# A change to a kernel

A Trainium2 kernel in Tile for eight cores. Each change is traced through the code before it is run; then its result is given, and at the end why.

## The inputs

From the reference program:

~~~python
kernel_name = 'mk_decoder_preln_d1_seqx_r4_e6a87b'
~~~

The reference program's inputs, by name, type and shape, before any split over the cores:

~~~text
x: bfloat16 [4, 512, 512]
ctx_2048: bfloat16 [4, 512, 512]
L0_attn_Wk: bfloat16 [512, 512]
L0_attn_Wv: bfloat16 [512, 512]
L0_attn_Wr: bfloat16 [512, 512]
L0_attn_Wo: bfloat16 [512, 512]
L0_attn_tm_k: bfloat16 [1, 1, 512]
L0_attn_tm_v: bfloat16 [1, 1, 512]
L0_attn_tm_r: bfloat16 [1, 1, 512]
L0_attn_time_decay: bfloat16 [512]
L0_attn_time_first: bfloat16 [512]
L0_attn_ln_g: bfloat16 [512]
L0_attn_ln_b: bfloat16 [512]
L0_xattn_w: bfloat16 [512]
L0_xattn_u: bfloat16 [512]
L0_ffn_gate_w: bfloat16 [1408, 512]
L0_ffn_up_w: bfloat16 [1408, 512]
L0_ffn_down_w: bfloat16 [512, 1408]
L0_ffn_gate_s: bfloat16 [1408]
L0_ffn_up_s: bfloat16 [1408]
L0_ffn_down_s: bfloat16 [512]
~~~

## The kernel

This version passes the check below.

~~~python
import numpy as np
from concourse import mybir
import concourse.bass as bass
from concourse import masks
A = mybir.AluOpType
F = mybir.ActivationFunctionType
F32 = mybir.dt.float32
BF = mybir.dt.bfloat16
GROUPS = [list(range(8))]
P, C, T, NJ, H = 128, 4, 256, 11, 128
IS, IH, HS = 176, 88, 64
EPS = 1e-5
BIG = 1.0e38
SHIFT = 20.0
def input_shard_spec():
    tok = (("core_a", "core_b"), "hbm", None)
    every = ("core_a", "core_b", "hbm")
    return {"x": tok, "ctx_2048": tok, "L0_ffn_gate_w": (every, None), "L0_ffn_up_w": (every, None),
            "L0_ffn_down_w": (every, None), "L0_ffn_gate_s": (every,), "L0_ffn_up_s": (every,),
            "L0_ffn_down_s": (every,)}
def kernel(tc, ins, outs):
    nc = tc.nc
    ve, sc, gp, pe, sp = nc.vector, nc.scalar, nc.gpsimd, nc.tensor, nc.sync
    table = np.zeros((8, P, 4), np.float32)
    for r in range(8):
        odd = float(r % 2)
        table[r, :, 0] = odd
        table[r, :, 1] = 1.0 - odd
        table[r, :, 2] = (odd - 1.0) * BIG
    table = nc.inline_tensor(table, name="parity_table")
    iota = nc.inline_tensor(np.tile(np.concatenate([np.arange(T), np.arange(H - 1, -1, -1)]).astype(np.float32), (P, 1)), name="step_table")
    with tc.sbuf_pool(name="sb", bufs=1) as sb, \
            tc.psum_pool(name="bk", bufs=5) as bkp, tc.psum_pool(name="tp", bufs=2) as tpp, tc.psum_pool(name="jk", bufs=1) as jkp, \
            tc.manual_schedule():
        shared = {"y2": "kb", "rd2": "rd", "e1": "d1", "e1v": "d2", "x2": "s1", "z3": "kbu",
                  "k2": "PL", "xc3": "xc1", "sq3": "sq1", "hdn": "nWk", "sg": "nWv", "ev": "xx", "dgc": "nWr", "rowmax": "mn", "junk2": "rl", "G": "xmWr", "lnd": "nWv2",
                  "or10": "tWk", "or11": "tWv"}
        def bank(shape=(P, C, H), dt=F32):
            return bkp.tile(list(shape), dt, name="bk", tag="bk")
        def tp(shape, dt):
            return tpp.tile(list(shape), dt, name="tp", tag="tp")
        def st(shape, dt, name, tag=None):
            return sb.tile(list(shape), dt, name=name, tag=tag or shared.get(name, name))
        hsl = [slice(0, H), slice(H, T)]
        jkw = st([P, 512], BF, "jkw")
        jk = jkp.tile([P, 512], F32, name="jk")
        gp.memset(jkw[:], 0.0)
        def keep_warm(n):
            for _ in range(n):
                pe.matmul(jk[:], jkw[:, 0:P], jkw[:], start=True, stop=True)
        def exchange(dst, src):
            with tc.collective(replica_groups=GROUPS, shared_outs=[dst[:]], sems=1) as cc:
                n = cc.remote_dma_broadcast_einops(dst[:], src, remote_sem=cc.sems[0], repeat="R p f -> S p R f")
                cc.wait_inc(cc.sems[0], n, acquire=[dst[:]])
        xt = st([P, 2, 512], BF, "xt")
        xv = ins["x"][0].rearrange("(a p) d -> a p d", p=P)
        wn = {n: st([P, C, 512], BF, "n" + n) for n in ("Wk", "Wv", "Wr", "Wo")}
        def wload(n):
            sp.dma_start(out=wn[n][:], in_=ins["L0_attn_" + n].rearrange("(m p) d -> p m d", p=P))
        pr1 = st([12, P], BF, "pr1")
        names = ("L0_attn_time_first", "L0_attn_ln_g", "L0_attn_ln_b", "L0_xattn_w", "L0_xattn_u")
        pr2 = st([4 * len(names), P], BF, "pr2")
        pr3 = st([4, IH], BF, "pr3")
        pr4 = st([1, HS], BF, "pr4")
        col = {n.split("_", 1)[1]: 4 * i for i, n in enumerate(names)}
        def pload(eng, i):
            eng.dma_start(out=pr2[4 * i:4 * i + 4, :], in_=ins[names[i]].rearrange("(c p) -> c p", p=P))
        par = st([P, 4], F32, "par")
        steps = st([P, T + H], F32, "steps")
        rsteps = steps[:, T:T + H]
        ct = st([P, 2, 512], BF, "ct")
        gsn = st([IH, 2, 512], BF, "gsn")
        usn = st([IH, 2, 512], BF, "usn")
        dsn = st([HS, NJ * P], BF, "dsn")
        sp.dma_start(out=xt[:, 0, :], in_=xv[0])
        sc.dma_start(out=xt[:, 1, :], in_=xv[1])
        for i, n in enumerate(("L0_attn_tm_k", "L0_attn_tm_v", "L0_attn_tm_r")):
            sp.dma_start(out=pr1[4 * i:4 * i + 4, :], in_=ins[n][0].rearrange("a (c p) -> (a c) p", p=P))
        wload("Wk")
        sp.dma_start(out=pr3[0:2, :], in_=ins["L0_ffn_gate_s"].rearrange("(a p) -> a p", p=IH))
        sp.dma_start(out=pr3[2:4, :], in_=ins["L0_ffn_up_s"].rearrange("(a p) -> a p", p=IH))
        sp.dma_start(out=pr4[:], in_=ins["L0_ffn_down_s"].rearrange("(a p) -> a p", p=HS))
        wload("Wv")
        pid_a = sc.partition_id()
        sc.dma_start(out=par[:], in_=table[bass.ds(pid_a, 1), :, :].rearrange("a p f -> (a p) f"))
        sp.dma_start(out=steps[:], in_=iota[:, :])
        slot = (ve.partition_id() // 2) * 2
        ident = st([P, P], BF, "ident")
        ones = st([P, P], BF, "ones")
        eps = st([P, 1], F32, "eps")
        nhalf = st([P, 1], F32, "nhalf")
        zero = st([P, 1], F32, "zero")
        masks.make_identity(nc, ident[:])
        gp.memset(ones[:], 1.0 / 512.0)
        gp.memset(eps[:], EPS)
        gp.memset(nhalf[:], -0.5)
        gp.memset(zero[:], 0.0)
        for i in range(len(names)):
            pload(gp, i)
        warm = st([P, 1], F32, "warm")
        sc.activation(warm[:], zero[:], F.Exp)
        bst = st([P, 2, 6], F32, "bst")
        mv = st([P, 2, 2], F32, "mv")
        v0 = st([P, 2], F32, "v0")
        rs0 = st([P, 2], F32, "rs0")
        xn = st([P, 2, 512], BF, "xn")
        tm = st([P, 12], F32, "tm")
        tmi = st([P, 3 * C], F32, "tmi")
        keep_warm(8)
        tp1 = bank([P, 12], BF)
        pe.transpose(tp1[:], pr1[:], ident[0:12, 0:12])
        sc.copy(tm[:], tp1[:])
        for a in range(2):
            ve.bn_stats(bst[:, a, :], xt[:, a, :])
            ve.bn_aggr(mv[:, a, :], bst[:, a, :])
            ve.tensor_scalar(v0[:, a:a + 1], mv[:, a, 1:2], EPS, None, A.add)
            gp.tensor_tensor(rs0[:, a:a + 1], v0[:, a:a + 1], nhalf[:], A.pow)
        nmu = st([P, 2], F32, "nmu")
        for a in range(2):
            ve.tensor_scalar(xn[:, a, :], xt[:, a, :], mv[:, a, 0:1], rs0[:, a:a + 1], A.subtract, A.mult)
            if a == 0:
                ve.tensor_scalar(tmi[:], tm[:], -1.0, 1.0, A.mult, A.add)
                ve.tensor_scalar(nmu[:], mv[:, :, 0], -1.0, None, A.mult)
        xcen = st([P, 2, 512], BF, "xcen")
        def xcenter(a):
            gp.tensor_scalar(xcen[:, a, :], xt[:, a, :], 1.0, nmu[:, a:a + 1], A.mult, A.add)
        xcenter(0)
        ptx = [bank([P, C, H], BF), bank([P, C, H], BF)]
        def xtrans(a):
            for c in range(C):
                pe.transpose(ptx[a][:, c, :], xn[:, a, c * P:(c + 1) * P], ident[:])
        wt = {n: st([P, C, 512], BF, "t" + n) for n in ("Wk", "Wv", "Wr", "Wo")}
        def wtrans(n, h):
            pt = tp([P, 2, 512], BF)
            for q in range(2):
                c = 2 * h + q
                for m in range(C):
                    pe.transpose(pt[:, q, m * P:(m + 1) * P], wn[n][:, m, c * P:(c + 1) * P], ident[:])
            return pt
        def wevac(n, h, pt, copy):
            copy(wt[n][:, 2 * h:2 * h + 2, :], pt[:])
        xx = st([P, C, T], BF, "xx")
        xs = st([P, C, T], BF, "xs")
        hs = st([P, C], BF, "hs")
        hr = st([P, 8, C], BF, "hr")
        xm = {n: [st([P, C, T], BF, "m%d%s" % (i, n)) for i in range(2)] for n in ("Wv", "Wr")}
        def mix(n, i, o):
            src, scale = ((xx, tm), (xs, tmi))[i]
            for c in range(C):
                gp.tensor_scalar(xm[n][i][:, c, :], src[:, c, :], scale[:, o + c:o + c + 1], 0.0, A.mult, A.add)
        xtrans(0)
        ve.tensor_copy(xx[:, :, hsl[0]], ptx[0][:])
        ve.tensor_copy(xs[:, :, 1:H + 1], ptx[0][:])
        xtrans(1)
        ve.tensor_copy(hs[:], ptx[1][:, :, H - 1])
        ve.tensor_copy(xx[:, :, hsl[1]], ptx[1][:])
        ve.tensor_copy(xs[:, :, H + 1:T], ptx[1][:, :, 0:H - 1])
        exchange(hr, hs[:])
        gp.memset(wn["Wr"][0:1, 0, 0:2], 0.0)
        gp.memset(wn["Wo"][0:1, 0, 0:2], 0.0)
        gp.memset(gsn[0:1, 0, 0:2], 0.0)
        gp.memset(ct[0:1, 0, 0:2], 0.0)
        wload("Wr")
        wload("Wo")
        sp.dma_start(out=gsn[:], in_=ins["L0_ffn_gate_w"].rearrange("(a p) d -> p a d", p=IH))
        sp.dma_start(out=usn[:], in_=ins["L0_ffn_up_w"].rearrange("(a p) d -> p a d", p=IH))
        sp.dma_start(out=dsn[:], in_=ins["L0_ffn_down_w"][:, :])
        xcenter(1)
        mix("Wv", 0, 4)
        sp.dma_start(out=ct[:], in_=ins["ctx_2048"][0].rearrange("(a p) d -> p a d", p=P))
        wk2 = st([P, C, 512], BF, "wk2")
        pq = st([P, 20], F32, "pq")
        fs = st([P, 5], F32, "fs")
        tp2 = bank([P, 25], BF)
        pe.transpose(tp2[:, 0:20], pr2[:], ident[0:20, 0:20])
        pe.transpose(tp2[0:IH, 20:24], pr3[:], ident[0:4, 0:4])
        pe.transpose(tp2[0:HS, 24:25], pr4[:], ident[0:1, 0:1])
        def ctrans(n, c, new):
            pt = new([P, 512], BF)
            for m in range(C):
                pe.transpose(pt[:, m * P:(m + 1) * P], wn[n][:, m, c * P:(c + 1) * P], ident[:])
            return pt
        def ve_scale(dst, c, pt, sk, o):
            ve.tensor_scalar(dst[:, c, :], pt[:], sk[:, o + c:o + c + 1], None, A.mult)
        def sc_scale(dst, c, pt, sk, o):
            sc.mul(dst[:, c, :], pt[:], sk[:, o + c:o + c + 1])
        kps = [bank([P, 2, T]), bank([P, 2, T])]
        def kmm(ps, w, rhs, c, first, last, ms=range(C)):
            for m in ms:
                pe.matmul(ps[m // 2][:, m % 2, :], w[:, c, m * P:(m + 1) * P], rhs[:, c, :], start=first and m % 2 == 0, stop=last and m % 2 == 1)
        wk = wt["Wk"]
        order = (0, 2, 1, 3)
        pk = {}
        for c in order:
            pk[c] = ctrans("Wk", c, tp if c in (0, 2) else bank)
        ve_scale(wk, 0, pk[0], tm, 0)
        sc_scale(wk, 2, pk[2], tm, 0)
        ve_scale(wk, 1, pk[1], tm, 0)
        sc_scale(wk, 3, pk[3], tm, 0)
        ve_scale(wk2, 0, pk[0], tmi, 0)
        sc_scale(wk2, 2, pk[2], tmi, 0)
        ve_scale(wk2, 1, pk[1], tmi, 0)
        ve_scale(wk2, 3, pk[3], tmi, 0)
        ve.tensor_scalar(xs[:, :, 0], hr[:, bass.ds(slot, 1), :].rearrange("p a f -> p (a f)"), par[:, 0:1], None, A.mult)
        for c in order:
            kmm(kps, wk, xx, c, c == 0, False)
        mix("Wv", 1, 4)
        mix("Wr", 0, 8)
        sc.copy(pq[:], tp2[:, 0:20])
        sc.copy(fs[0:IH, 0:4], tp2[0:IH, 20:24])
        sc.copy(fs[0:HS, 4:5], tp2[0:HS, 24:25])
        def prms(n, k=C):
            return pq[:, col[n]:col[n] + k]
        kb = st([P, C, T], BF, "kb")
        for m2 in range(2):
            for i, c in enumerate((0, 1, 3, 2)):
                kmm(kps, wk2, xs, c, False, i == 3, (2 * m2, 2 * m2 + 1))
        hgb = st([P, 2 * C], F32, "hgb")
        uu = st([P, 2, C], F32, "uu")
        ew = st([P, C], F32, "ew")
        eu = st([P, C], F32, "eu")
        G = st([P, C, T], BF, "G")
        Gr = st([P, C, H], BF, "Gr")
        g128 = st([P, C], F32, "g128")
        def wcol(c):
            return pq[:, col["xattn_w"] + c:col["xattn_w"] + c + 1]
        sc.activation(ew[:], prms("xattn_w"), F.Exp)
        sc.copy(kb[:, 0:2, :], kps[0][:])
        sc.copy(kb[:, 2:4, :], kps[1][:])
        wv = [wtrans("Wv", 0), wtrans("Wv", 1)]
        wevac("Wv", 0, wv[0], sc.copy)
        wevac("Wv", 1, wv[1], sc.copy)
        dgf = st([IH, 4, IH], BF, "dgf")
        gp.tensor_tensor(dgf[:], ident[0:IH, 0:IH].unsqueeze(1).to_broadcast([IH, 4, IH]),
                         fs[0:IH, 0:4].unsqueeze(2).to_broadcast([IH, 4, IH]), A.mult)
        def proj(n):
            ps = [bank([P, 2, T]), bank([P, 2, T])]
            for i in range(2):
                for c in range(C):
                    kmm(ps, wt[n], xm[n][i], c, i == 0 and c == 0, i == 1 and c == C - 1)
            return ps
        vps = proj("Wv")
        PL = st([P, C, T], BF, "PL")
        for c in range(C):
            ve.tensor_tensor_scan(PL[:, c, :], zero[:, 0:1].to_broadcast([P, T]), kb[:, c, :], -BIG, A.add, A.max)
        mE = st([P, C], F32, "mE")
        mR = st([P, 8, C], F32, "mR")
        nmE = st([P, C], F32, "nmE")
        ve.tensor_copy(mE[:], PL[:, :, T - 1])
        ve.tensor_scalar(nmE[:], PL[:, :, T - 1], -1.0, None, A.mult)
        exchange(mR, mE[:])
        mix("Wr", 1, 8)
        wr = [wtrans("Wr", 0), wtrans("Wr", 1)]
        kbu = st([P, C, T], BF, "kbu")
        gp.tensor_tensor(kbu[:], kb[:], prms("attn_time_first").unsqueeze(2).to_broadcast([P, C, T]), A.add)
        vb = st([P, C, T], BF, "vb")
        ve.tensor_scalar(uu[:, 0, :], prms("xattn_u"), -60.0, 85.0, A.max, A.min)
        ve.tensor_scalar(hgb[:], pq[:, col["attn_ln_g"]:col["attn_ln_g"] + 2 * C], 0.5, None, A.mult)
        ve.tensor_scalar(uu[:, 1, :], uu[:, 0, :], 0.0, 0.5, A.max, A.mult)
        ve.tensor_scalar(uu[:, 1, :], uu[:, 1, :], -SHIFT, None, A.add)
        wmean = st([P, C], F32, "wmean")
        wmeanb = st([P, C], BF, "wmeanb")
        woc = st([P, C, 512], BF, "woc")
        def wo_mean():
            pm = bank([P, C])
            for c in range(C):
                for m in range(C):
                    pe.matmul(pm[:, c:c + 1], wn["Wo"][:, m, c * P:(c + 1) * P], ones[:, 0:1], start=c == 0 and m == 0, stop=c == C - 1 and m == C - 1)
            return pm
        def wo_unit(h):
            pt = wtrans("Wo", h)
            for q in range(2):
                c = 2 * h + q
                sc.activation(woc[:, c, :], pt[:, q, :], F.Identity, bias=wmean[:, c:c + 1])
        f2l = st([P, C, T], BF, "f2l")
        cE = st([P, 2, C], F32, "cE")
        cR = st([P, 8, 2 * C], F32, "cR")
        junk = st([P, C, T], BF, "junk", "xs")
        for c in range(C):
            sc.activation(f2l[:, c, :], kb[:, c, :], F.Exp, bias=nmE[:, c:c + 1], accum_out=cE[:, 1, c:c + 1])
        wevac("Wr", 0, wr[0], sc.copy)
        for m2 in range(2):
            sc.copy(vb[:, 2 * m2:2 * m2 + 2, :], vps[m2][:])
        dgd = st([HS, HS], BF, "dgd")
        gl, ul, dl = st([P, C, IS], BF, "gl"), st([P, C, IS], BF, "ul"), st([P, NJ, HS], BF, "dl")
        def share(src, dst, o):
            for h in range(2):
                pt = tp([P, 2, IS], F32)
                for q in range(2):
                    c = 2 * h + q
                    for a in range(2):
                        pe.matmul(pt[:, q, a * IH:(a + 1) * IH], src[:, a, c * P:(c + 1) * P], dgf[:, o + a, :], start=True, stop=True)
                sc.copy(dst[:, 2 * h:2 * h + 2, :], pt[:])
        def share_down():
            for j0, j1 in ((0, 8), (8, NJ)):
                pt = tp([P, j1 - j0, HS], F32)
                for j in range(j0, j1):
                    pe.matmul(pt[:, j - j0, :], dsn[:, j * P:(j + 1) * P], dgd[:], start=True, stop=True)
                sc.copy(dl[:, j0:j1, :], pt[:])
        def share_g():
            share(gsn, gl, 0)
            share(usn, ul, 2)
        mc = st([P, C], F32, "mc")
        ve.tensor_scalar(mc[:], mR[:, bass.ds(slot, 1), :].rearrange("p a f -> p (a f)"), par[:, 0:1], par[:, 2:3], A.mult, A.add)
        PP = st([P, C, T], BF, "PP")
        PS1 = st([P, C, T], BF, "PS1")
        for c in range(C):
            ve.tensor_scalar(PP[:, c, :], PL[:, c, :], mc[:, c:c + 1], None, A.max)
        ve.tensor_copy(PS1[:, :, 0], mc[:])
        d2 = st([P, C, T], BF, "d2")
        ve.tensor_tensor(d2[:], kb[:], PP[:], A.subtract)
        ve.tensor_copy(PS1[:, :, 1:T], PP[:, :, 0:T - 1])
        f2 = st([P, C, T], BF, "f2")
        sc.activation(f2[:], d2[:], F.Exp)
        d1 = st([P, C, T], BF, "d1")
        ve.tensor_tensor(d1[:], PS1[:], PP[:], A.subtract)
        wevac("Wr", 1, wr[1], ve.tensor_copy)
        f1 = st([P, C, T], BF, "f1")
        sc.activation(f1[:], d1[:], F.Exp)
        rps = proj("Wr")
        pm_wo = wo_mean()
        keep_warm(4)
        s1 = st([P, C, T], BF, "s1")
        for c in range(C):
            ve.tensor_tensor_reduce(out=junk[:, c, :], in0=f2l[:, c, :], in1=vb[:, c, :], scale=1.0, scalar=0.0,
                                    op0=A.mult, op1=A.add, accum_out=cE[:, 0, c:c + 1])
        exchange(cR, cE[:].rearrange("p a c -> p (a c)"))
        ve.tensor_tensor(s1[:], kbu[:], PS1[:], A.subtract)
        f2v = st([P, C, T], BF, "f2v")
        rl = st([P, C, T], BF, "rl")
        mn = st([P, C, T], BF, "mn")
        ve.tensor_scalar(mn[:], s1[:], 0.0, None, A.min)
        ve.tensor_scalar(rl[:], s1[:], 0.0, None, A.max)
        th = st([P, C, T], BF, "th")
        eb = st([P, C, T], BF, "eb")
        ea = st([P, C, T], BF, "ea")
        sc.activation(eb[:], mn[:], F.Exp)
        sc.activation(ea[:], rl[:], F.Exp, scale=-1.0)
        sc.mul(wmean[:], pm_wo[:], -1.0)
        sc.copy(wmeanb[:], pm_wo[:])
        for m2 in range(2):
            sc.activation(th[:, 2 * m2:2 * m2 + 2, :], rps[m2][:], F.Tanh, scale=0.5)
        sc.preload_act_table_set("natural_log_exp_and_others")
        ev = st([P, C, T], BF, "ev")
        gT, uT, dT = st([P, C, 8, IS], BF, "gT"), st([P, C, 8, IS], BF, "uT"), st([P, 8, NJ, HS], BF, "dT")
        def gather(dst, src):
            with tc.collective(replica_groups=GROUPS, shared_outs=[dst[:]], sems=1) as cc:
                inc = sum(cc.remote_dma_broadcast_einops(dst[:, c, :, :], src[:, c, :], remote_sem=cc.sems[0], repeat="R p i -> S p R i")
                          for c in range(C))
                cc.wait_inc(cc.sems[0], inc, acquire=[dst[:]])
        sc.activation(eu[:], uu[:, 0, :], F.Exp)
        deu = st([P, C, P], BF, "deu")
        def evh(h):
            gp.tensor_tensor(ev[:, :, hsl[h]], eb[:, :, hsl[h]], vb[:, :, hsl[h]], A.mult)
        ab0 = st([P, 2 * C], F32, "ab0")
        cs = cR[:, bass.ds(slot, 1), :].rearrange("p a f -> p (a f)")
        AA = st([P, C, T + 2], BF, "AA")
        BB = st([P, C, T + 2], BF, "BB")
        ve.tensor_scalar(ab0[:], cs, par[:, 0:1], None, A.mult)
        ve.tensor_scalar(ab0[:, C:], ab0[:, C:], par[:, 1:2], None, A.add)
        ve.tensor_copy(AA[:, :, 0], ab0[:, 0:C])
        ve.tensor_copy(BB[:, :, 0], ab0[:, C:])
        def scan1(S, val, o, h):
            for c in range(C):
                init = ab0[:, o + c:o + c + 1] if h == 0 else S[:, c, H:H + 1]
                ve.tensor_tensor_scan(S[:, c, 1 + h * H:1 + h * H + H], f1[:, c, hsl[h]], val[:, c, hsl[h]], init, A.mult, A.add)
        gr = st([P, C, T], BF, "gr")
        br = st([P, C, T], BF, "br")
        def gains():
            for c in range(C):
                gp.tensor_scalar(br[:, c, :], th[:, c, :], hgb[:, C + c:C + c + 1], hgb[:, C + c:C + c + 1], A.mult, A.add)
            for c in range(C):
                gp.tensor_scalar(gr[:, c, :], th[:, c, :], hgb[:, c:c + 1], hgb[:, c:c + 1], A.mult, A.add)
        y = st([P, C, T], BF, "y")
        den = st([P, C, T], BF, "den", "m1Wv")
        num = st([P, C, T], BF, "num", "m0Wr")
        lnd = st([P, C, T], F32, "lnd")
        rd = st([P, C, T], BF, "rd")
        pden, pnum = [None] * 2, [None] * 2
        def den1(h):
            ve.tensor_tensor(den[:, :, hsl[h]], ea[:, :, hsl[h]], BB[:, :, hsl[h]], A.mult)
            pden[h] = bank()
            for c in range(C):
                pe.matmul(pden[h][:, c, :], ident[:], eb[:, c, hsl[h]], start=True, stop=False)
                pe.matmul(pden[h][:, c, :], ident[:], den[:, c, hsl[h]], start=False, stop=True)
            sc.activation(lnd[:, :, hsl[h]], pden[h][:], F.Ln)
            sc.activation(rd[:, :, hsl[h]], lnd[:, :, hsl[h]], F.Exp, scale=-1.0)
        def num1(h):
            ve.tensor_tensor(num[:, :, hsl[h]], ea[:, :, hsl[h]], AA[:, :, hsl[h]], A.mult)
            pnum[h] = bank()
            for c in range(C):
                pe.matmul(pnum[h][:, c, :], ident[:], ev[:, c, hsl[h]], start=True, stop=False)
                pe.matmul(pnum[h][:, c, :], ident[:], num[:, c, hsl[h]], start=False, stop=True)
        def y1(h):
            ve.tensor_tensor(y[:, :, hsl[h]], pnum[h][:], rd[:, :, hsl[h]], A.mult)
        class Norm:
            def __init__(self, src, name):
                self.src = src
                self.xc = st([P, C, T], BF, "xc" + name)
                self.sq = st([P, C, T], BF, "sq" + name)
                self.lv = st([P, T], F32, "lv" + name)
                self.rs = st([P, 1, T], BF, "rs" + name)
                self.ps = [None, None]
            def mean(self, h):
                self.ps[h] = bank([P, 2, H])
                for c in range(C):
                    pe.matmul(self.ps[h][:, 0, :], ones[:], self.src[:, c, hsl[h]], start=c == 0, stop=c == C - 1)
            def center(self, h):
                s = hsl[h]
                ve.tensor_tensor(self.xc[:, :, s], self.src[:, :, s], self.ps[h][:, 0:1, :].to_broadcast([P, C, H]), A.subtract)
            def var(self, h):
                s = hsl[h]
                ve.tensor_tensor(self.sq[:, :, s], self.xc[:, :, s], self.xc[:, :, s], A.mult)
                if self.ps[h] is None:
                    self.ps[h] = bank([P, 2, H])
                for c in range(C):
                    pe.matmul(self.ps[h][:, 1, :], ones[:], self.sq[:, c, s], start=c == 0, stop=c == C - 1)
                sc.activation(self.lv[:, s], self.ps[h][:, 1, :], F.Ln, bias=eps[:])
                sc.activation(self.rs[:, 0, s], self.lv[:, s], F.Exp, scale=-0.5)
            def rsb(self, h):
                return self.rs[:, :, hsl[h]].to_broadcast([P, C, H])
        n1 = Norm(y, "1")
        n2 = Norm(None, "2")
        rw = st([P, C, T], BF, "rw")
        x1c = [None, None]
        def x1start(h, lst, w, xr, ps):
            lst[h] = ps
            for m in range(C):
                pe.matmul(lst[h][:, m, :], xr[:, h, m * P:(m + 1) * P], ident[:], start=m == 0, stop=False)
                for c in range(C):
                    pe.matmul(lst[h][:, m, :], w[:, c, m * P:(m + 1) * P], br[:, c, hsl[h]], start=False, stop=False)
        def x1end(h, lst, w):
            for m in range(C):
                for c in range(C):
                    pe.matmul(lst[h][:, m, :], w[:, c, m * P:(m + 1) * P], rw[:, c, hsl[h]], start=False, stop=m == C - 1 and c == C - 1)
        def gain(h):
            ve.tensor_tensor(rw[:, :, hsl[h]], n1.xc[:, :, hsl[h]], gr[:, :, hsl[h]], A.mult)
        def rw1(h):
            s = hsl[h]
            ve.tensor_tensor(rw[:, :, s], rw[:, :, s], n1.rsb(h), A.mult)
            x1end(h, x1c, woc)
            sc.copy(n2.xc[:, :, s], x1c[h][:])
        k2 = st([P, C, T], BF, "k2")
        def kk(h):
            ve.tensor_tensor(k2[:, :, hsl[h]], n2.xc[:, :, hsl[h]], n2.rsb(h), A.mult)
        v2 = st([P, C, T], BF, "v2")
        def exchange_dt():
            with tc.collective(replica_groups=GROUPS, shared_outs=[dT[:]], sems=1) as cc:
                n = cc.remote_dma_broadcast_einops(dT[:].rearrange("p r j i -> p r (j i)"), dl[:].rearrange("p j i -> p (j i)"),
                                                   remote_sem=cc.sems[0], repeat="R p i -> S p R i")
                cc.wait_inc(cc.sems[0], n, acquire=[dT[:]])
        mu1 = st([P, 2], F32, "mu1")
        def mu(h):
            pm = bank([P, 1])
            for i, t in enumerate((br, rw)):
                for c in range(C):
                    pe.matmul(pm[:], t[:, c, hsl[h]], wmeanb[:, c:c + 1], start=i == 0 and c == 0, stop=i == 1 and c == C - 1)
            ve.tensor_tensor(mu1[:, h:h + 1], pm[:], nmu[:, h:h + 1], A.subtract)
        evh(0)
        evh(1)
        gains()
        scan1(BB, f2, C, 0)
        den1(0)
        ve.tensor_tensor(f2v[:], f2[:], vb[:], A.mult)
        keep_warm(3)
        scan1(AA, f2v, 0, 0)
        num1(0)
        wo_unit(0)
        wo_unit(1)
        scan1(BB, f2, C, 1)
        y1(0)
        n1.mean(0)
        den1(1)
        scan1(AA, f2v, 0, 1)
        n1.center(0)
        num1(1)
        n1.var(0)
        gain(0)
        x1start(0, x1c, woc, xcen, bank())
        share(gsn, gl, 0)
        gather(gT, gl)
        y1(1)
        n1.mean(1)
        rw1(0)
        n1.center(1)
        n1.var(1)
        share(usn, ul, 2)
        gather(uT, ul)
        x1start(1, x1c, woc, xcen, bank())
        gain(1)
        n2.var(0)
        ptc = tp([P, C, T], BF)
        for a in range(2):
            for c in range(C):
                pe.transpose(ptc[:, c, a * P:(a + 1) * P], ct[:, a, c * P:(c + 1) * P], ident[:])
        sc.copy(v2[:], ptc[:])
        rw1(1)
        kk(0)
        gp.tensor_tensor(deu[:], ident[:].unsqueeze(1).to_broadcast([P, C, P]), eu[:].unsqueeze(2).to_broadcast([P, C, P]), A.mult)
        gp.tensor_tensor(dgd[:], ident[0:HS, 0:HS], fs[0:HS, 4:5].to_broadcast([HS, HS]), A.mult)
        m2E = st([P, 2, C], F32, "m2E")
        m2x = st([P, C], F32, "m2x")
        m2R = st([P, 8, C], F32, "m2R")
        b1 = st([P, 2, C], F32, "b1")
        e1 = st([P, C, T], BF, "e1")
        e1v = st([P, C, T], BF, "e1v")
        PQ = [[st([P, C, H + 2], BF, "PQ%d%d" % (i, h)) for h in range(2)] for i in range(2)]
        for i in range(2):
            gp.memset(PQ[i][0][:, :, 0:1], 0.0)
        rowmax = st([P, C, H], BF, "rowmax")
        def kmax(h, dst):
            ve.tensor_tensor(rowmax[:, :, 0:64], k2[:, :, h * H:h * H + 64], k2[:, :, h * H + 64:h * H + H], A.max)
            ve.tensor_tensor(rowmax[:, :, 64:96], rowmax[:, :, 0:32], rowmax[:, :, 32:64], A.max)
            ve.tensor_reduce(dst, rowmax[:, :, 64:96], mybir.AxisListType.X, A.max)
        def bias2(h):
            ve.scalar_tensor_tensor(b1[:, h, :], m2E[:, h, :], -1.0, uu[:, 1, :], A.mult, A.subtract)
        def e2(h):
            for c in range(C):
                sc.activation(e1[:, c, hsl[h]], k2[:, c, hsl[h]], F.Exp, bias=b1[:, h, c:c + 1])
        def ev2(h):
            ve.tensor_tensor(e1v[:, :, hsl[h]], e1[:, :, hsl[h]], v2[:, :, hsl[h]], A.mult)
        def scan2(i, h):
            E = (e1v, e1)[i]
            for c in range(C):
                init = 0.0 if h == 0 else PQi[:, i, c:c + 1]
                ve.tensor_tensor_scan(PQ[i][h][:, c, 1:H + 1], ew[:, c:c + 1].to_broadcast([P, H]), E[:, c, hsl[h]], init, A.mult, A.add)
        PQi = st([P, 2, C], F32, "PQi")
        pqs = st([P, 2, C], F32, "pqs")
        pq2E = st([P, 2, C], F32, "pq2E")
        pq2R = st([P, 8, 2 * C], F32, "pq2R")
        fab = st([P, C], F32, "fab")
        n2p = [[None, None], [None, None]]
        def pe2(i, h):
            n2p[i][h] = bank()
            for c in range(C):
                pe.matmul(n2p[i][h][:, c, :], deu[:, c, :], (e1v, e1)[i][:, c, hsl[h]], start=c == 0, stop=False)
                pe.matmul(n2p[i][h][:, c, :], ident[:], PQ[i][h][:, c, 0:H], start=False, stop=False)
        kmax(0, m2E[:, 0, :])
        bias2(0)
        e2(0)
        n2.var(1)
        sc.activation(g128[:], prms("xattn_w"), F.Exp, scale=float(H))
        for c in range(C):
            sc.activation(Gr[:, c, :], rsteps, F.Exp, scale=wcol(c))
        for c in range(C):
            sc.activation(G[:, c, :], steps[:, 0:T], F.Exp, scale=wcol(c))
        share_down()
        scan2(1, 0)
        ev2(0)
        kk(1)
        kmax(1, m2x[:])
        ve.tensor_tensor(m2E[:, 1, :], m2E[:, 0, :], m2x[:], A.max)
        bias2(1)
        exchange(m2R, m2E[:, 1, :])
        e2(1)
        dmab = st([P, C], F32, "dmab")
        ve.tensor_tensor(dmab[:], m2E[:, 0, :], m2E[:, 1, :], A.subtract)
        sc.activation(fab[:], dmab[:], F.Exp)
        scan2(0, 0)
        pe2(1, 0)
        pe2(0, 0)
        for i in range(2):
            ve.tensor_tensor(PQi[:, i, :], PQ[i][0][:, :, H], fab[:], A.mult)
        ev2(1)
        junk2 = st([P, C, H], BF, "junk2")
        for i in range(2):
            for c in range(C):
                ve.tensor_tensor_reduce(out=junk2[:, c, :], in0=(e1v, e1)[i][:, c, hsl[1]], in1=Gr[:, c, :], scale=1.0, scalar=0.0,
                                        op0=A.mult, op1=A.add, accum_out=pqs[:, i, c:c + 1])
        for i in range(2):
            ve.tensor_tensor(pq2E[:, i, :], PQi[:, i, :], g128[:], A.mult)
        ve.tensor_tensor(pq2E[:], pq2E[:], pqs[:], A.add)
        exchange(pq2R, pq2E[:].rearrange("p a c -> p (a c)"))
        dm = st([P, 2, C], F32, "dm")
        fac = st([P, 2, C], F32, "fac")
        for h in range(2):
            ve.tensor_tensor(dm[:, h, :], m2R[:, bass.ds(slot, 1), :].rearrange("p a f -> p (a f)"), m2E[:, h, :], A.subtract)
        sc.activation(fac[:], dm[:], F.Exp)
        for i in range(2):
            ve.tensor_copy(PQ[i][1][:, :, 0], PQi[:, i, :])
        for h in range(2):
            mu(h)
        pqc = st([P, 2, 2, C], F32, "pqc")
        def carry(h):
            for i in range(2):
                ve.scalar_tensor_tensor(pqc[:, h, i, :], pq2R[:, bass.ds(slot, 1), i * C:(i + 1) * C].rearrange("p a f -> p (a f)"),
                                        par[:, 0:1], fac[:, h, :], A.mult, A.mult)
        dgc = st([P, 2, 2, C, P], BF, "dgc")
        x2 = st([P, C, T], BF, "x2")
        y2 = st([P, C, T], BF, "y2")
        lnd2 = st([P, C, T], F32, "lnd2", "lnd")
        rd2 = st([P, C, T], BF, "rd2")
        def dmul(eng, h, i, c):
            if eng is sc:
                sc.mul(dgc[:, h, i, c, :], ident[:], pqc[:, h, i, c:c + 1])
            else:
                ve.tensor_scalar(dgc[:, h, i, c, :], ident[:], pqc[:, h, i, c:c + 1], None, A.mult)
        def fix_den(h):
            for c, eng in ((0, ve), (2, sc), (1, ve), (3, sc)):
                dmul(eng, h, 1, c)
            for n, c in enumerate((0, 2, 1, 3)):
                pe.matmul(n2p[1][h][:, c, :], dgc[:, h, 1, c, :], G[:, c, hsl[h]], start=False, stop=n == 3)
            sc.activation(lnd2[:, :, hsl[h]], n2p[1][h][:], F.Ln)
            sc.activation(rd2[:, :, hsl[h]], lnd2[:, :, hsl[h]], F.Exp, scale=-1.0)
        def fix_num(h):
            for c in range(C):
                dmul(ve, h, 0, c)
                pe.matmul(n2p[0][h][:, c, :], dgc[:, h, 0, c, :], G[:, c, hsl[h]], start=False, stop=c == C - 1)
        n3 = Norm(x2, "3")
        z3 = st([P, C, T], BF, "z3")
        def yy(h):
            s = hsl[h]
            ve.tensor_tensor(y2[:, :, s], n2p[0][h][:], rd2[:, :, s], A.mult)
        def xx2(h):
            s = hsl[h]
            ve.tensor_tensor(x2[:, :, s], y2[:, :, s], n2.xc[:, :, s], A.add)
            n3.mean(h)
        def zz(h):
            ve.tensor_tensor(z3[:, :, hsl[h]], n3.xc[:, :, hsl[h]], n3.rsb(h), A.mult)
        exchange_dt()
        keep_warm(10)
        carry(0)
        fix_den(0)
        fix_num(0)
        scan2(1, 1)
        keep_warm(4)
        yy(0)
        xx2(0)
        carry(1)
        keep_warm(2)
        pe2(1, 1)
        n3.center(0)
        n3.var(0)
        scan2(0, 1)
        fix_den(1)
        keep_warm(2)
        pe2(0, 1)
        zz(0)
        fix_num(1)
        hdn = st([P, NJ, T], BF, "hdn")
        sg = st([P, NJ, T], BF, "sg")
        groups = ((0, 4), (4, 8), (8, NJ))
        def gateup(a, g):
            s = hsl[a]
            j0, j1 = groups[g]
            k = j1 - j0
            bks = []
            held[a, g] = bks
            for w in (gT, uT):
                bkt = bank()
                for j in range(j0, j1):
                    for c in range(C):
                        pe.matmul(bkt[:, j - j0, :], w[:, c, :, :].rearrange("p r i -> p (r i)")[:, j * P:(j + 1) * P], z3[:, c, s], start=c == 0, stop=c == C - 1)
                bks.append(bkt)
        def act(a, g):
            s = hsl[a]
            j0, j1 = groups[g]
            k = j1 - j0
            bks = held[a, g]
            sc.activation(sg[:, j0:j1, s], bks[0][:, 0:k, :], F.Silu)
            ve.tensor_tensor(hdn[:, j0:j1, s], bks[1][:, 0:k, :], sg[:, j0:j1, s], A.mult)
        held = {}
        def down(a, cut):
            s = hsl[a]
            w = 512 // cut
            outc = [st([P, 8, w], BF, "or%d%d" % (a, b)) for b in range(cut)]
            with tc.collective(replica_groups=GROUPS, shared_outs=[o[:] for o in outc], sems=cut) as cc:
                inc = []
                op = [tp([P, w], F32) for _ in range(cut)]
                for b in range(cut):
                    for c in range(b * C // cut, (b + 1) * C // cut):
                        pe.matmul(op[b][:, c * P - b * w:(c + 1) * P - b * w], x2[:, c, s], ident[:], start=c == b * C // cut, stop=False)
                    for j in range(8):
                        pe.matmul(op[b][:], hdn[:, j, s], dT[:, b * 8 // cut:(b + 1) * 8 // cut, j, :], start=False, stop=False)
                for b in range(cut):
                    for j in range(8, NJ):
                        pe.matmul(op[b][:], hdn[:, j, s], dT[:, b * 8 // cut:(b + 1) * 8 // cut, j, :], start=False, stop=j == NJ - 1)
                    ob = st([P, w], BF, "ob%d%d" % (a, b))
                    ve.tensor_scalar(ob[:], op[b][:], mu1[:, a:a + 1], None, A.add)
                    inc.append(cc.remote_dma_broadcast_einops(outc[b][:], ob[:], remote_sem=cc.sems[b], repeat="R p f -> S p R f"))
                for b in range(cut):
                    cc.wait_inc(cc.sems[b], inc[b], acquire=[outc[b][:]])
            dst = outs[0][:, :, :].flatten().rearrange("(r a p b d) -> a b p r d", r=8, a=2, p=P, b=cut)
            for b in range(cut):
                sp.dma_start(out=dst[a, b], in_=outc[b][:])
        gateup(0, 0)
        yy(1)
        xx2(1)
        n3.center(1)
        gateup(0, 1)
        n3.var(1)
        act(0, 0)
        gateup(0, 2)
        zz(1)
        act(0, 1)
        act(0, 2)
        down(0, 1)
        for g in range(3):
            gateup(1, g)
            act(1, g)
        down(1, 2)
~~~

## The check

Each version is built for the chip and then run in the instruction-level simulator with its race detector on. The run must end, and the outputs must be finite and agree with the reference within bounds. A version can fail by a data race, a semaphore race, a deadlock, NaN or inf, wrong values, a read of memory that it has not written, or a refusal by the build. The simulator fills memory that was never written with NaN and refuses most reads of bytes that still belong to an earlier tile. Tile gives a tile its slot at its first write; tiles of one tag take their slots in the order in which the code first writes them, while other ready work may be reordered; a deadlock over slots is found when the kernel is built.

## Change 1, to the kernel above

~~~diff
--- before.py
+++ after.py
@@ -93,6 +93,8 @@
         masks.make_identity(nc, ident[:])
         gp.memset(ones[:], 1.0 / 512.0)
         gp.memset(eps[:], EPS)
+        unit = st([P, P], BF, "unit")
+        gp.memset(unit[:], 1.0)
         gp.memset(nhalf[:], -0.5)
         gp.memset(zero[:], 0.0)
         for i in range(len(names)):
@@ -130,8 +132,8 @@
             for c in range(C):
                 pe.transpose(ptx[a][:, c, :], xn[:, a, c * P:(c + 1) * P], ident[:])
         wt = {n: st([P, C, 512], BF, "t" + n) for n in ("Wk", "Wv", "Wr", "Wo")}
-        def wtrans(n, h):
-            pt = tp([P, 2, 512], BF)
+        def wtrans(n, h, new=tp):
+            pt = new([P, 2, 512], BF)
             for q in range(2):
                 c = 2 * h + q
                 for m in range(C):
@@ -143,7 +145,8 @@
         xs = st([P, C, T], BF, "xs")
         hs = st([P, C], BF, "hs")
         hr = st([P, 8, C], BF, "hr")
-        xm = {n: [st([P, C, T], BF, "m%d%s" % (i, n)) for i in range(2)] for n in ("Wv", "Wr")}
+        xm = {"Wv": [st([P, C, T], BF, "m0Wv")], "Wr": [st([P, C, T], BF, "m%dWr" % i) for i in range(2)]}
+        diff = st([P, C, T], BF, "diff")
         def mix(n, i, o):
             src, scale = ((xx, tm), (xs, tmi))[i]
             for c in range(C):
@@ -166,7 +169,6 @@
         sp.dma_start(out=usn[:], in_=ins["L0_ffn_up_w"].rearrange("(a p) d -> p a d", p=IH))
         sp.dma_start(out=dsn[:], in_=ins["L0_ffn_down_w"][:, :])
         xcenter(1)
-        mix("Wv", 0, 4)
         sp.dma_start(out=ct[:], in_=ins["ctx_2048"][0].rearrange("(a p) d -> p a d", p=P))
         wk2 = st([P, C, 512], BF, "wk2")
         pq = st([P, 20], F32, "pq")
@@ -202,10 +204,14 @@
         ve_scale(wk2, 1, pk[1], tmi, 0)
         ve_scale(wk2, 3, pk[3], tmi, 0)
         ve.tensor_scalar(xs[:, :, 0], hr[:, bass.ds(slot, 1), :].rearrange("p a f -> p (a f)"), par[:, 0:1], None, A.mult)
+        ve.tensor_tensor(diff[:], xx[:], xs[:], A.subtract)
+        for c in range(C):
+            ve.tensor_scalar(diff[:, c, :], diff[:, c, :], tm[:, 4 + c:5 + c], None, A.mult)
+        ve.tensor_tensor(xm["Wv"][0][:], diff[:], xs[:], A.add)
         for c in order:
             kmm(kps, wk, xx, c, c == 0, False)
-        mix("Wv", 1, 4)
         mix("Wr", 0, 8)
+        mix("Wr", 1, 8)
         sc.copy(pq[:], tp2[:, 0:20])
         sc.copy(fs[0:IH, 0:4], tp2[0:IH, 20:24])
         sc.copy(fs[0:HS, 4:5], tp2[0:HS, 24:25])
@@ -235,10 +241,12 @@
                          fs[0:IH, 0:4].unsqueeze(2).to_broadcast([IH, 4, IH]), A.mult)
         def proj(n):
             ps = [bank([P, 2, T]), bank([P, 2, T])]
-            for i in range(2):
+            k = len(xm[n])
+            for i in range(k):
                 for c in range(C):
-                    kmm(ps, wt[n], xm[n][i], c, i == 0 and c == 0, i == 1 and c == C - 1)
+                    kmm(ps, wt[n], xm[n][i], c, i == 0 and c == 0, i == k - 1 and c == C - 1)
             return ps
+        wr = [wtrans("Wr", 0, bank), wtrans("Wr", 1, bank)]
         vps = proj("Wv")
         PL = st([P, C, T], BF, "PL")
         for c in range(C):
@@ -249,15 +257,12 @@
         ve.tensor_copy(mE[:], PL[:, :, T - 1])
         ve.tensor_scalar(nmE[:], PL[:, :, T - 1], -1.0, None, A.mult)
         exchange(mR, mE[:])
-        mix("Wr", 1, 8)
-        wr = [wtrans("Wr", 0), wtrans("Wr", 1)]
+        wevac("Wr", 0, wr[0], ve.tensor_copy)
+        wevac("Wr", 1, wr[1], ve.tensor_copy)
+        rps = proj("Wr")
         kbu = st([P, C, T], BF, "kbu")
         gp.tensor_tensor(kbu[:], kb[:], prms("attn_time_first").unsqueeze(2).to_broadcast([P, C, T]), A.add)
         vb = st([P, C, T], BF, "vb")
-        ve.tensor_scalar(uu[:, 0, :], prms("xattn_u"), -60.0, 85.0, A.max, A.min)
-        ve.tensor_scalar(hgb[:], pq[:, col["attn_ln_g"]:col["attn_ln_g"] + 2 * C], 0.5, None, A.mult)
-        ve.tensor_scalar(uu[:, 1, :], uu[:, 0, :], 0.0, 0.5, A.max, A.mult)
-        ve.tensor_scalar(uu[:, 1, :], uu[:, 1, :], -SHIFT, None, A.add)
         wmean = st([P, C], F32, "wmean")
         wmeanb = st([P, C], BF, "wmeanb")
         woc = st([P, C, 512], BF, "woc")
@@ -268,7 +273,7 @@
                     pe.matmul(pm[:, c:c + 1], wn["Wo"][:, m, c * P:(c + 1) * P], ones[:, 0:1], start=c == 0 and m == 0, stop=c == C - 1 and m == C - 1)
             return pm
         def wo_unit(h):
-            pt = wtrans("Wo", h)
+            pt = wo[h]
             for q in range(2):
                 c = 2 * h + q
                 sc.activation(woc[:, c, :], pt[:, q, :], F.Identity, bias=wmean[:, c:c + 1])
@@ -278,7 +283,6 @@
         junk = st([P, C, T], BF, "junk", "xs")
         for c in range(C):
             sc.activation(f2l[:, c, :], kb[:, c, :], F.Exp, bias=nmE[:, c:c + 1], accum_out=cE[:, 1, c:c + 1])
-        wevac("Wr", 0, wr[0], sc.copy)
         for m2 in range(2):
             sc.copy(vb[:, 2 * m2:2 * m2 + 2, :], vps[m2][:])
         dgd = st([HS, HS], BF, "dgd")
@@ -314,32 +318,32 @@
         sc.activation(f2[:], d2[:], F.Exp)
         d1 = st([P, C, T], BF, "d1")
         ve.tensor_tensor(d1[:], PS1[:], PP[:], A.subtract)
-        wevac("Wr", 1, wr[1], ve.tensor_copy)
         f1 = st([P, C, T], BF, "f1")
         sc.activation(f1[:], d1[:], F.Exp)
-        rps = proj("Wr")
         pm_wo = wo_mean()
-        keep_warm(4)
+        wo = [wtrans("Wo", 0), wtrans("Wo", 1)]
+        keep_warm(6)
+        sc.mul(wmean[:], pm_wo[:], -1.0)
+        sc.copy(wmeanb[:], pm_wo[:])
+        th = st([P, C, T], BF, "th")
+        for m2 in range(2):
+            sc.activation(th[:, 2 * m2:2 * m2 + 2, :], rps[m2][:], F.Tanh, scale=0.5)
         s1 = st([P, C, T], BF, "s1")
         for c in range(C):
             ve.tensor_tensor_reduce(out=junk[:, c, :], in0=f2l[:, c, :], in1=vb[:, c, :], scale=1.0, scalar=0.0,
                                     op0=A.mult, op1=A.add, accum_out=cE[:, 0, c:c + 1])
         exchange(cR, cE[:].rearrange("p a c -> p (a c)"))
+        f2v = st([P, C, T], BF, "f2v")
+        gp.tensor_tensor(f2v[:], f2[:], vb[:], A.mult)
         ve.tensor_tensor(s1[:], kbu[:], PS1[:], A.subtract)
-        f2v = st([P, C, T], BF, "f2v")
         rl = st([P, C, T], BF, "rl")
         mn = st([P, C, T], BF, "mn")
         ve.tensor_scalar(mn[:], s1[:], 0.0, None, A.min)
         ve.tensor_scalar(rl[:], s1[:], 0.0, None, A.max)
-        th = st([P, C, T], BF, "th")
         eb = st([P, C, T], BF, "eb")
         ea = st([P, C, T], BF, "ea")
         sc.activation(eb[:], mn[:], F.Exp)
         sc.activation(ea[:], rl[:], F.Exp, scale=-1.0)
-        sc.mul(wmean[:], pm_wo[:], -1.0)
-        sc.copy(wmeanb[:], pm_wo[:])
-        for m2 in range(2):
-            sc.activation(th[:, 2 * m2:2 * m2 + 2, :], rps[m2][:], F.Tanh, scale=0.5)
         sc.preload_act_table_set("natural_log_exp_and_others")
         ev = st([P, C, T], BF, "ev")
         gT, uT, dT = st([P, C, 8, IS], BF, "gT"), st([P, C, 8, IS], BF, "uT"), st([P, 8, NJ, HS], BF, "dT")
@@ -348,19 +352,25 @@
                 inc = sum(cc.remote_dma_broadcast_einops(dst[:, c, :, :], src[:, c, :], remote_sem=cc.sems[0], repeat="R p i -> S p R i")
                           for c in range(C))
                 cc.wait_inc(cc.sems[0], inc, acquire=[dst[:]])
+        ve.tensor_scalar(uu[:, 0, :], prms("xattn_u"), -60.0, 85.0, A.max, A.min)
+        ve.tensor_scalar(hgb[:], pq[:, col["attn_ln_g"]:col["attn_ln_g"] + 2 * C], 0.5, None, A.mult)
+        ve.tensor_scalar(uu[:, 1, :], uu[:, 0, :], 0.0, 0.5, A.max, A.mult)
+        ve.tensor_scalar(uu[:, 1, :], uu[:, 1, :], -SHIFT, None, A.add)
         sc.activation(eu[:], uu[:, 0, :], F.Exp)
         deu = st([P, C, P], BF, "deu")
         def evh(h):
             gp.tensor_tensor(ev[:, :, hsl[h]], eb[:, :, hsl[h]], vb[:, :, hsl[h]], A.mult)
+        abc = st([P, 2 * C], F32, "abc")
+        gp.memset(abc[:, 0:C], 0.0)
+        ve.tensor_copy(abc[:, C:], par[:, 1:2].to_broadcast([P, C]))
         ab0 = st([P, 2 * C], F32, "ab0")
         cs = cR[:, bass.ds(slot, 1), :].rearrange("p a f -> p (a f)")
         AA = st([P, C, T + 2], BF, "AA")
         BB = st([P, C, T + 2], BF, "BB")
-        ve.tensor_scalar(ab0[:], cs, par[:, 0:1], None, A.mult)
-        ve.tensor_scalar(ab0[:, C:], ab0[:, C:], par[:, 1:2], None, A.add)
-        ve.tensor_copy(AA[:, :, 0], ab0[:, 0:C])
-        ve.tensor_copy(BB[:, :, 0], ab0[:, C:])
+        ve.scalar_tensor_tensor(ab0[:], cs, par[:, 0:1], abc[:], A.mult, A.add)
         def scan1(S, val, o, h):
+            if h == 0:
+                ve.tensor_copy(S[:, :, 0], ab0[:, o:o + C])
             for c in range(C):
                 init = ab0[:, o + c:o + c + 1] if h == 0 else S[:, c, H:H + 1]
                 ve.tensor_tensor_scan(S[:, c, 1 + h * H:1 + h * H + H], f1[:, c, hsl[h]], val[:, c, hsl[h]], init, A.mult, A.add)
@@ -372,7 +382,7 @@
             for c in range(C):
                 gp.tensor_scalar(gr[:, c, :], th[:, c, :], hgb[:, c:c + 1], hgb[:, c:c + 1], A.mult, A.add)
         y = st([P, C, T], BF, "y")
-        den = st([P, C, T], BF, "den", "m1Wv")
+        den = st([P, C, T], BF, "den", "diff")
         num = st([P, C, T], BF, "num", "m0Wr")
         lnd = st([P, C, T], F32, "lnd")
         rd = st([P, C, T], BF, "rd")
@@ -417,6 +427,19 @@
                     pe.matmul(self.ps[h][:, 1, :], ones[:], self.sq[:, c, s], start=c == 0, stop=c == C - 1)
                 sc.activation(self.lv[:, s], self.ps[h][:, 1, :], F.Ln, bias=eps[:])
                 sc.activation(self.rs[:, 0, s], self.lv[:, s], F.Exp, scale=-0.5)
+            def var_col(self, h):
+                s = hsl[h]
+                ve.tensor_tensor(self.sq[:, :, s], self.xc[:, :, s], self.xc[:, :, s], A.mult)
+                pc = tp([P, 1], F32)
+                for c in range(C):
+                    pe.matmul(pc[:], self.sq[:, c, s], ones[:, 0:1], start=c == 0, stop=c == C - 1)
+                vc = st([P, 2], F32, "vcol")
+                ve.tensor_scalar(vc[:, 0:1], pc[:], EPS, None, A.add)
+                gp.tensor_tensor(vc[:, 1:2], vc[:, 0:1], nhalf[:], A.pow)
+                dg = st([P, P], BF, "dgv")
+                ve.tensor_scalar(dg[:], ident[:], vc[:, 1:2], None, A.mult)
+                self.rp = tp([P, 1, H], F32)
+                pe.matmul(self.rp[:, 0, :], unit[:], dg[:], start=True, stop=True)
             def rsb(self, h):
                 return self.rs[:, :, hsl[h]].to_broadcast([P, C, H])
         n1 = Norm(y, "1")
@@ -456,36 +479,38 @@
                 for c in range(C):
                     pe.matmul(pm[:], t[:, c, hsl[h]], wmeanb[:, c:c + 1], start=i == 0 and c == 0, stop=i == 1 and c == C - 1)
             ve.tensor_tensor(mu1[:, h:h + 1], pm[:], nmu[:, h:h + 1], A.subtract)
+        gp.tensor_tensor(dgd[:], ident[0:HS, 0:HS], fs[0:HS, 4:5].to_broadcast([HS, HS]), A.mult)
         evh(0)
         evh(1)
         gains()
         scan1(BB, f2, C, 0)
         den1(0)
-        ve.tensor_tensor(f2v[:], f2[:], vb[:], A.mult)
         keep_warm(3)
         scan1(AA, f2v, 0, 0)
         num1(0)
         wo_unit(0)
         wo_unit(1)
+        x1start(0, x1c, woc, xcen, bank())
+        share(gsn, gl, 0)
+        gather(gT, gl)
         scan1(BB, f2, C, 1)
         y1(0)
         n1.mean(0)
+        share(usn, ul, 2)
+        gather(uT, ul)
         den1(1)
         scan1(AA, f2v, 0, 1)
         n1.center(0)
         num1(1)
         n1.var(0)
+        share_down()
+        exchange_dt()
         gain(0)
-        x1start(0, x1c, woc, xcen, bank())
-        share(gsn, gl, 0)
-        gather(gT, gl)
         y1(1)
         n1.mean(1)
         rw1(0)
         n1.center(1)
         n1.var(1)
-        share(usn, ul, 2)
-        gather(uT, ul)
         x1start(1, x1c, woc, xcen, bank())
         gain(1)
         n2.var(0)
@@ -497,7 +522,6 @@
         rw1(1)
         kk(0)
         gp.tensor_tensor(deu[:], ident[:].unsqueeze(1).to_broadcast([P, C, P]), eu[:].unsqueeze(2).to_broadcast([P, C, P]), A.mult)
-        gp.tensor_tensor(dgd[:], ident[0:HS, 0:HS], fs[0:HS, 4:5].to_broadcast([HS, HS]), A.mult)
         m2E = st([P, 2, C], F32, "m2E")
         m2x = st([P, C], F32, "m2x")
         m2R = st([P, 8, C], F32, "m2R")
@@ -542,9 +566,6 @@
         sc.activation(g128[:], prms("xattn_w"), F.Exp, scale=float(H))
         for c in range(C):
             sc.activation(Gr[:, c, :], rsteps, F.Exp, scale=wcol(c))
-        for c in range(C):
-            sc.activation(G[:, c, :], steps[:, 0:T], F.Exp, scale=wcol(c))
-        share_down()
         scan2(1, 0)
         ev2(0)
         kk(1)
@@ -556,6 +577,8 @@
         dmab = st([P, C], F32, "dmab")
         ve.tensor_tensor(dmab[:], m2E[:, 0, :], m2E[:, 1, :], A.subtract)
         sc.activation(fab[:], dmab[:], F.Exp)
+        for c in range(C):
+            sc.activation(G[:, c, :], steps[:, 0:T], F.Exp, scale=wcol(c))
         scan2(0, 0)
         pe2(1, 0)
         pe2(0, 0)
@@ -617,7 +640,6 @@
             n3.mean(h)
         def zz(h):
             ve.tensor_tensor(z3[:, :, hsl[h]], n3.xc[:, :, hsl[h]], n3.rsb(h), A.mult)
-        exchange_dt()
         keep_warm(10)
         carry(0)
         fix_den(0)
@@ -688,11 +710,11 @@
         xx2(1)
         n3.center(1)
         gateup(0, 1)
-        n3.var(1)
         act(0, 0)
+        n3.var_col(1)
         gateup(0, 2)
-        zz(1)
         act(0, 1)
+        ve.tensor_tensor(z3[:, :, hsl[1]], n3.xc[:, :, hsl[1]], n3.rp[:].to_broadcast([P, C, H]), A.mult)
         act(0, 2)
         down(0, 1)
         for g in range(3):
~~~

### Trace

1. The hunks in order.
   - New `unit` [P,P] BF, set to 1.0 on gp.
   - `wtrans` takes a pool argument `new`.
   - `xm["Wv"]` loses its second tile. A new `diff` takes its place, and `mix("Wv", 0, 4)` goes.
   - After the `xs[:, :, 0]` write, VectorE forms `diff` and `xm["Wv"][0]`. `mix("Wr",1,8)` moves up.
   - `proj` loops over `len(xm[n])`. `wr` moves to tag `bk`, with evacuation on ve and `rps` earlier.
   - The `uu`/`hgb` lines move down. `wo` transposes are hoisted out of `wo_unit`. The `wmean`, `wmeanb` and `th` lines move up. `f2v` goes to gp.
   - `abc` is new, and `ab0` becomes one `scalar_tensor_tensor`. Column 0 of AA/BB is written inside `scan1`.
   - `den` takes tag `diff`.
   - `var_col` is new (`vcol`, `dgv`, two tp tiles).
   - `dgd`, `x1start(0)`, both gathers, `share_down` and `exchange_dt` move earlier. `G` moves later.
   - The tail uses `var_col(1)` and a multiply by `n3.rp`.

2. The V mix. Before, the Wv projection summed W·(xx·tm) and W·(xs·(1−tm)). Now `diff = (xx − xs)·tm[:, 4+c:5+c]` and `xm = diff + xs`, which equals xx·tm + xs·(1−tm). Columns 4..7 match the old offset 4. Is xs complete? Columns 1..255 come from the ptx copies, and column 0 is the VectorE line directly above. All bytes are written, and the added rounding is one bf16 step.

3. `proj("Wv")` with k=1: c=0 has first true; c=3 has `i == k - 1`, so last is true. Each bank [P,2,256] fp32 is 2048 bytes. Start occurs only at even m, so the odd half finds its bits clear and overwrites, as the Trainium skill's PSUM page describes. For Wr, k=2 reproduces the old flags.

4. `bk` slots (5), counted in code order. After `tp1` and the two `ptx` banks come `tp2`, `pk[1]`, `pk[3]`, `kps0`, `kps1`. Then `wr0`, `wr1`: [P,2,512] bf16 is 2048 bytes, one bank each. Can they get slots? By that point in the code `tp2` is released by the `pq`/`fs` copies, `pk` by the scales and `kps` by the `kb` copies. `vps` makes four live. `rps0` is the fifth.
   - `rps1` needs a release. `wevac("Wr", ...)` on ve precedes `proj("Wr")` in the code and depends on the scans over `kb`, not on rps. Two slots free.
   - `pm_wo`: vps 2 + rps 2 + 1 = 5; vps are released by the `vb` copies, earlier in the code.

5. `tp` slots (2). `wv0`, `wv1` are released by ACT copies. `wo0`, `wo1` then hold both slots until `wo_unit(0)` and `wo_unit(1)`. Does any tp tile get its first write in between? `wo_mean`, `den1` and `num1` use bank only, and `share(gsn...)` stands after `wo_unit(1)`. `wo_unit` needs `wmean`, which ACT writes from `pm_wo` earlier in its own order. No cycle.

6. Banks in the main sequence. `den1(0)` opens and closes pden0. `num1(0)` opens pnum0, and x1c0 opens: 2. `y1(0)` closes pnum0; n1.ps[0] makes 2; pden1 makes 3 and closes; pnum1 makes 3. `n1.var(0)` closes n1.ps[0], and `y1(1)` closes pnum1. `mean(1)` gives 2, and `rw1(0)` closes x1c0. The peak is 3 of 5. The open x1c0 group has its own bank, so starts in other banks do not clear its bits.

7. Operands of the early `x1start(0)`: `woc` from both `wo_unit` calls, `br` from `gains()`, and `xcen[:,0]`; all stand before it. `rw` enters only in `x1end`, after `gain(0)`.

8. `share_down` reads `dgd`, now written before `evh(0)` from `fs`, and `dsn`, loaded long before. `exchange_dt` reads `dl`, completed by `share_down` two lines up. dT has its own tag and no earlier tenant, so early remote writes overwrite nothing. Could the earlier collectives wait in a circle across cores? Each source depends only on preceding lines, and all eight cores issue gT, uT, dT, m2R, pq2R in one order. The semaphore and acquire lines are unchanged.

9. `ab0 = cs·par0 + abc`: the first half adds 0.0, the second par1 = 1−odd, the old values. `abc` halves are written by gp and ve before the read. The AA/BB column 0 copy precedes the scans, and therefore precedes `den1` and `num1`, which read columns 0..127. `eu`, `gains` and `bias2` read `uu`/`hgb` after their moved writes.

10. Tag reuse. `den` follows `diff`, whose last reader is the `xm` add. `num` on `m0Wr` follows `proj("Wr")`. `junk` on `xs` follows `mix("Wr",1)` and the kmm reads. `ev` on `xx` follows its readers. `f2v` on gp touches only SBUF (`f2`, `vb`), both written before, and the first AA scan comes later.

11. `var_col(1)`. The stationary operand is sq [features, 128 tokens], the moving operand `ones[:,0:1]` = 1/512: pc [128,1] is the per-token variance. VectorE adds EPS from PSUM; gp takes pow −0.5 from SBUF only. `dg` is ident times rstd per partition. `unit.T @ dg` gives rp[i,j] = rstd_j, which is the row broadcast `rs` used to hold. bf16 rounding of rstd existed already.
    - Slots: pc and rp use two tp tiles. Earlier tp tiles are all read out, and rp is read before `down(0,1)` takes its tile. No tp allocation lies between.
    - The z3 multiply has one PSUM input, within the skill's limit for VectorE. `z3[:, :, hsl[1]]` is written before `gateup(1, 0)`.

12. Banks in the tail: n2p[0][1], two of gateup(0,0), n3.ps[1] = 4. `yy(1)` and `center(1)` close two. gateup(0,1) gives 4, `act(0,0)` closes two, gateup(0,2) gives 4. n3.ps[1] is now released earlier than before. The unwritten `rs3`/`lv3` second halves have no reader, since `zz(1)` and `n3.var(1)` are gone.

13. Space: `diff` replaces an equal tag; `unit`, `dgv`, `abc` and `vcol` add about 600 bytes. A rough sum of the tags is near 200 KiB, against about 208 KiB usable, with some KiB to spare.

14. Moved activations: Tanh now falls between Exp calls. The skill's ScalarE page puts both in `exp_and_others`, and loads are inserted automatically. `G` is written before `fix_den(0)`.

15. Forecast: no fault found. The riskiest new access is the two-slot tp hold by `wo`, closed by `wo_unit(1)` standing before `share(gsn, gl, 0)`; next is rp, closed by the z3 multiply before `down(0, 1)`. A pass is expected.

Verdict before the run: it passes the check (chance of passing: 85 in 100).

### Result

The version passed the check.

## Why change 1 passed

A near version read memory that it had not written, or went out of bounds:

~~~text
concourse.bass_interp.WorkerFailure: Worker process crashed during simulation: 1 (exit code 1), 2 (exit code 1), 3 (exit code 1), 5 (exit code 1), 6 (exit code 1), 7 (exit code 1), 8 (exit code 1)
Worker 1 raised RuntimeError: Attempt to read data for sbuf tensor uu_329 (id: 54) accessed memory that's uninitialized
(The other workers' errors are in this exception's `raised`, and on stderr.)
~~~

From that version to this one:

~~~diff
--- before.py
+++ after.py
@@ -353,12 +353,12 @@
                           for c in range(C))
                 cc.wait_inc(cc.sems[0], inc, acquire=[dst[:]])
+        ve.tensor_scalar(uu[:, 0, :], prms("xattn_u"), -60.0, 85.0, A.max, A.min)
+        ve.tensor_scalar(hgb[:], pq[:, col["attn_ln_g"]:col["attn_ln_g"] + 2 * C], 0.5, None, A.mult)
+        ve.tensor_scalar(uu[:, 1, :], uu[:, 0, :], 0.0, 0.5, A.max, A.mult)
+        ve.tensor_scalar(uu[:, 1, :], uu[:, 1, :], -SHIFT, None, A.add)
         sc.activation(eu[:], uu[:, 0, :], F.Exp)
         deu = st([P, C, P], BF, "deu")
         def evh(h):
             gp.tensor_tensor(ev[:, :, hsl[h]], eb[:, :, hsl[h]], vb[:, :, hsl[h]], A.mult)
-        ve.tensor_scalar(uu[:, 0, :], prms("xattn_u"), -60.0, 85.0, A.max, A.min)
-        ve.tensor_scalar(hgb[:], pq[:, col["attn_ln_g"]:col["attn_ln_g"] + 2 * C], 0.5, None, A.mult)
-        ve.tensor_scalar(uu[:, 1, :], uu[:, 0, :], 0.0, 0.5, A.max, A.mult)
-        ve.tensor_scalar(uu[:, 1, :], uu[:, 1, :], -SHIFT, None, A.add)
         abc = st([P, 2 * C], F32, "abc")
         gp.memset(abc[:, 0:C], 0.0)
~~~

The easiest place to break was the moved `uu` block. The change takes the four `ve.tensor_scalar` lines for `uu` and `hgb` from beside `kbu`, far above any reader outside the block, down to just before `sc.activation(eu[:], uu[:, 0, :], F.Exp)`. That activation is the first reader of `uu` outside the block. In the base kernel the block's early position protected it.

The deciding rule comes from the code and the message: a read depends only on writes that stand before it in the program. A write placed after the read is ordered behind it and cannot supply its bytes.

In this version `ve.tensor_scalar(uu[:, 0, :], prms("xattn_u"), -60.0, 85.0, A.max, A.min)` stands above the activation, so the read on ScalarE waits for VectorE. `hgb` is written before `gains()` is called, and `uu[:, 1, :]` before `bias2(0)`.

The near version differs only in placing the same four lines below `evh`, after the activation. Its run stopped with "sbuf tensor uu_329" and "accessed memory that's uninitialized". The message names the tensor but not the instruction. The reader is the `eu` activation, since the only other reader of `uu` outside the block is `bias2`, which is first called below the block in both versions.

The shown run settles the simulator's verdict only; on a chip this is not run.

The trace in hindsight. The forecast was right. Step 9 closed the deciding risk with "read `uu`/`hgb` after their moved writes", though without quoting the lines; step 15 ranked the `wo` slots and `rp` as riskier.

False: step 12, "n3.ps[1] = 4". `yy(1)` reads n2p[0][1] before `xx2(1)` opens n3.ps[1], so only 3 banks are live there. False: step 8, "two lines up"; `share_down()` is the line directly above `exchange_dt()`. False: step 4, "`rps0` is the fifth". Both `wevac("Wr", ...)` lines release `wr0` and `wr1` above `proj("Wr")`, so `rps0` is the third live bank beside the two of `vps`.

Step 13's "near 200 KiB" is given without the terms of its sum. Its "about 600 bytes" recounts to 256 + 256 + 32 + 8 = 552 before padding.

The pass settles the doubts on slots, space and early collectives for the build and simulator.

To carry over. When a block of setup writes is moved later in a Tile kernel, find the first reader of each buffer it writes and check that the block still stands above it, even when the reader is on another engine.
